# Repartitioning of the head pairs between the resident first phase and the streamed second phase, with new K/V slots, weight order and ring sizes

A Trainium2 kernel in raw Bass for eight cores, reviewed for correctness before it was run.

## The reference

~~~python
import numpy as np
import jax
import jax.numpy as jnp
def _softmax(x, axis=-1):
    return jax.nn.softmax(x, axis=axis)
def _gelu(x):
    return jax.nn.gelu(x, approximate=True)
def _silu(x):
    return jax.nn.silu(x)
def _sigmoid(x):
    return jax.nn.sigmoid(x)
def _layernorm(x, axis=-1, eps=1e-5):
    m = jnp.mean(x, axis=axis, keepdims=True)
    v = jnp.var(x, axis=axis, keepdims=True)
    return (x - m) / jnp.sqrt(v + eps)
def _scatter_add(tgt, idx, src, axis=0):
    return tgt.at[idx].add(src)
def _segment_sum(src, seg, n):
    return jax.ops.segment_sum(src, seg, n)
kernel_name = 'mk_seq_postln_d1_jaxref_1024_42c891'
def setup_inputs(seed: int = 0):
    np.random.seed(seed)
    _w = jnp.asarray
    def _L0_attn_setup():
        import jax, jax.numpy as jnp
        import numpy as np
        D_MODEL = 1024
        NUM_HEADS = 16
        HEAD_DIM = D_MODEL // NUM_HEADS
        B, L = (2, 2048)
        key = jax.random.key(seed)
        k1, k2, k3 = jax.random.split(key, 3)
        x = jax.random.normal(k1, (B, L, D_MODEL), dtype=jnp.float32)
        w_qkv = jax.random.normal(k2, (D_MODEL, 3 * D_MODEL), dtype=jnp.float32) / np.sqrt(D_MODEL)
        w_out = jax.random.normal(k3, (D_MODEL, D_MODEL), dtype=jnp.float32) / np.sqrt(D_MODEL)
        return {'x': x, 'w_qkv': w_qkv, 'w_out': w_out}
    _L0_attn_in = _L0_attn_setup()
    def _L0_ffn_setup():
        import jax, jax.numpy as jnp
        import numpy as np
        EPS = 1e-08
        def _ternary_linear(x, w):
            alpha = jnp.mean(jnp.abs(w))
            w_t = jnp.sign(w) * (jnp.abs(w) > 0.5 * alpha).astype(w.dtype)
            w_q = w + jax.lax.stop_gradient(w_t - w)
            d = x.shape[-1]
            rms = jnp.sqrt(jnp.sum(x * x, axis=-1, keepdims=True)) / jnp.sqrt(jnp.asarray(d, x.dtype))
            x_norm = x / (rms + EPS)
            return jnp.einsum('bsd,fd->bsf', x_norm, w_q)
        key = jax.random.key(seed)
        k1, k2, k3 = jax.random.split(key, 3)
        d_model, d_ff = (1024, 4096)
        B, S = (4, 4096)
        x = jax.random.normal(k1, (B, S, d_model), dtype=jnp.float32)
        w_up = jax.random.normal(k2, (d_ff, d_model), dtype=jnp.float32) * 0.02
        w_down = jax.random.normal(k3, (d_model, d_ff), dtype=jnp.float32) * 0.02
        return {'x': x, 'w_up': w_up, 'w_down': w_down}
    _L0_ffn_in = _L0_ffn_setup()
    _d = {
        "L0_attn_x": _L0_attn_in["x"],
        "L0_attn_w_qkv": _L0_attn_in["w_qkv"],
        "L0_attn_w_out": _L0_attn_in["w_out"],
        "L0_ffn_w_up": _L0_ffn_in["w_up"],
        "L0_ffn_w_down": _L0_ffn_in["w_down"],
    }
    _x0 = _d["L0_attn_x"]
    _d["L0_attn_x"] = jax.random.normal(jax.random.fold_in(jax.random.key(seed), 1), (8, 4096, 1024), dtype=_x0.dtype)
    del _x0
    return _d
def reference(L0_attn_x, L0_attn_w_qkv, L0_attn_w_out, L0_ffn_w_up, L0_ffn_w_down):
    def _L0_attn_ref(x, w_qkv, w_out):
        import jax, jax.numpy as jnp
        import numpy as np
        D_MODEL = 1024
        NUM_HEADS = 16
        HEAD_DIM = D_MODEL // NUM_HEADS
        B, L = (2, 2048)
        Bx, Lx, _ = x.shape
        qkv = (x @ w_qkv).reshape(Bx, Lx, 3, NUM_HEADS, HEAD_DIM)
        q = jnp.transpose(qkv[:, :, 0], (0, 2, 1, 3))
        k = jnp.transpose(qkv[:, :, 1], (0, 2, 1, 3))
        v = jnp.transpose(qkv[:, :, 2], (0, 2, 1, 3))
        scores = jnp.einsum('bhqd,bhkd->bhqk', q, k) / np.sqrt(HEAD_DIM).astype(np.float32)
        causal = jnp.triu(jnp.ones((Lx, Lx), dtype=bool), k=1)
        scores = jnp.where(causal, jnp.finfo(scores.dtype).min, scores)
        attn = jax.nn.softmax(scores, axis=-1)
        out = jnp.einsum('bhqk,bhkd->bhqd', attn, v)
        out = jnp.transpose(out, (0, 2, 1, 3)).reshape(Bx, Lx, D_MODEL)
        return out @ w_out
    def _L0_ffn_ref(x, w_up, w_down):
        import jax, jax.numpy as jnp
        import numpy as np
        EPS = 1e-08
        def _ternary_linear(x, w):
            alpha = jnp.mean(jnp.abs(w))
            w_t = jnp.sign(w) * (jnp.abs(w) > 0.5 * alpha).astype(w.dtype)
            w_q = w + jax.lax.stop_gradient(w_t - w)
            d = x.shape[-1]
            rms = jnp.sqrt(jnp.sum(x * x, axis=-1, keepdims=True)) / jnp.sqrt(jnp.asarray(d, x.dtype))
            x_norm = x / (rms + EPS)
            return jnp.einsum('bsd,fd->bsf', x_norm, w_q)
        h = jax.nn.gelu(_ternary_linear(x, w_up), approximate=False)
        return _ternary_linear(h, w_down)
    x = L0_attn_x
    x = _layernorm(x + _L0_attn_ref(x, L0_attn_w_qkv, L0_attn_w_out), axis=-1)
    x = _layernorm(x + _L0_ffn_ref(x, L0_ffn_w_up, L0_ffn_w_down), axis=-1)
    return x
~~~

## The kernel before

This version passed the check below.

~~~python
from collections import deque
from contextlib import ExitStack
import ml_dtypes
import numpy as np
import concourse.bass as bass
import concourse.mybir as mybir
from concourse.bass_utils import run_bass_kernel_spmd
F32 = mybir.dt.float32
BF16 = mybir.dt.bfloat16
FP8 = mybir.dt.float8e4
AF = mybir.ActivationFunctionType
ALU = mybir.AluOpType
AX = mybir.AxisListType
S = 4096
D = 1024
H = 16
FF = 4096
NP = 8
NCH = 8
NT = 32
NFB = 32
G1 = 4
G2 = NP - G1
EPS_LN = 1e-5
EPS_RMS = 1e-8
NSLOT = 3
KV_SLOT = {0: 0, 1: 1, 2: 2, 3: 0, 6: 1, 7: 2}
STREAM = (4, 5)
NKV = 7
W_ORDER = [0, 1, 2, 4, 3, 5, 6, 7]
ORDER2 = [4, 6, 5, 7]
UP_SLOT = 0
MM512, MM256, MM128 = 216.0, 112.0, 58.0
QKV_NS = 16 * MM512 + 32 * MM128
class Lane:
    def __init__(self, name):
        self.name = name
        self.items = []
        self.count = 0
        self.passed = {}
    def after(self, *tokens):
        for tok in tokens:
            if tok is not None and self.passed.get(tok[0], 0) < tok[1]:
                self.passed[tok[0]] = tok[1]
                self.items.append(["wait", tok, None, None])
    def put(self, op, *args, **kw):
        self.items.append([op, args, kw, None])
    def done(self):
        self.count += 1
        self.items[-1][3] = (self.name, 1)
        return (self.name, self.count)
    def dma(self, ring, out, in_):
        sem, val = ring.take()
        self.items.append(["dma_start", (out, in_), {}, (sem, 16)])
        return (sem, val)
    def play(self, ops, wait_ge, sems):
        for op, args, kw, inc in self.items:
            if op == "wait":
                wait_ge(sems[args[0]], args[1])
            else:
                ins = ops[op](*args, **kw)
                if inc is not None:
                    ins.then_inc(sems[inc[0]], inc[1])
class Ring:
    def __init__(self, name, size):
        self.names = [f"q_{name}{i}" for i in range(size)]
        self.n = 0
    def take(self):
        k, turn = self.n % len(self.names), self.n // len(self.names) + 1
        self.n += 1
        return (self.names[k], 16 * turn)
    def newest(self):
        size = len(self.names)
        return [(self.names[k], 16 * ((self.n - 1 - k) // size + 1))
                for k in range(min(size, self.n))]
class Banks:
    def __init__(self, tensors):
        self.tensors = tensors
        self.free = [None] * len(tensors)
        self.order = deque(range(len(tensors)))
    def take(self):
        k = self.order.popleft()
        return k, self.tensors[k]
    def give(self, k, token):
        self.free[k] = token
        self.order.append(k)
class Work:
    def __init__(self):
        self.gens = deque()
        self.credit = 0.0
        self.done = 0.0
        self.total = 0.0
        self.later = []
    def add(self, *gens):
        self.gens.extend(gens)
    def left(self):
        return max(self.total - self.done, 0.0)
    def defer(self, pieces, fn):
        self.later.append([pieces, fn])
    def tick(self, n=1):
        for item in self.later:
            item[0] -= n
        due = [fn for left, fn in self.later if left <= 0]
        self.later = [item for item in self.later if item[0] > 0]
        for fn in due:
            fn()
    def step(self):
        while self.gens:
            try:
                cost = next(self.gens[0])
                self.done += cost
                self.tick()
                return cost
            except StopIteration:
                self.gens.popleft()
        return None
    def pull(self, ns):
        self.credit += ns
        while self.credit > 0:
            cost = self.step()
            if cost is None:
                self.credit = 0.0
                return
            self.credit -= cost
    def finish(self):
        while self.step() is not None:
            pass
        while self.later:
            self.tick()
        self.credit = 0.0
def woven(main, every, *small):
    small = deque(small)
    for n, cost in enumerate(main):
        yield cost
        if n % every == every - 1 and small:
            yield from small.popleft()
    for gen in small:
        yield from gen
def build_program():
    nc = bass.Bass("TRN2", target_bir_lowering=False)
    x_h = nc.dram_tensor("x", [S, D], F32, kind="ExternalInput")
    xt_h = nc.dram_tensor("xt", [NCH, 128, 8 * 512], F32, kind="ExternalInput")
    wqkv_h = nc.dram_tensor("w_qkv", [NP, 3, 128, 1024], F32,
                            kind="ExternalInput")
    wout_h = nc.dram_tensor("w_out", [D, D], F32, kind="ExternalInput")
    wup_h = nc.dram_tensor("w_up", [NFB, 128, 1024], F32, kind="ExternalInput")
    wdn_h = nc.dram_tensor("w_down", [NFB, 128, 1024], F32,
                           kind="ExternalInput")
    out_h = nc.dram_tensor("out", [S, D], F32, kind="ExternalOutput")
    att_h = nc.dram_tensor("att_s", [S, 128 * G1], BF16)
    q_h = nc.dram_tensor("q_s", [G2, 128, S], BF16)
    kv_h = nc.dram_tensor("kv_s", [len(STREAM), NCH, 128, 1032], BF16)
    wup8_h = nc.dram_tensor("wup8_s", [128, NFB * 1024], FP8)
    wdn8_h = nc.dram_tensor("wdn8_s", [128, NFB * 1024], FP8)
    bf = ml_dtypes.bfloat16
    idn_h = nc.inline_tensor(np.eye(128, dtype=bf), "idn")
    tri_h = nc.inline_tensor(np.triu(np.ones((128, 128), np.float32)).astype(bf),
                             "tri")
    blk_np = np.zeros((128, 128), np.float32)
    blk_np[0:64, 0:64] = 1.0
    blk_np[64:128, 64:128] = 1.0
    blk_h = nc.inline_tensor(blk_np.astype(bf), "blk")
    o64_h = nc.inline_tensor(np.full((128, 128), 1.0 / 64.0, np.float32)
                             .astype(bf), "o64")
    onef_h = nc.inline_tensor(np.ones((128, 128), np.float32), "onef")
    pw_h = nc.inline_tensor(np.tile(np.array([[0.5, -0.5, -1.0]],
                                             np.float32), (128, 1)), "pw")
    ctx = ExitStack()
    def sb(stack, name, shape, dtype):
        return stack.enter_context(nc.sbuf_tensor(name, shape, dtype))
    idn = sb(ctx, "idn_s", [128, 128], BF16)
    tri = sb(ctx, "tri_s", [128, 128], BF16)
    blk = sb(ctx, "blk_s", [128, 128], BF16)
    o64 = sb(ctx, "o64_s", [128, 128], BF16)
    onef = sb(ctx, "onef_s", [128, 128], F32)
    pw = sb(ctx, "pw_s", [128, 3], F32)
    def power(k, n):
        return bass.AP(pw, k, [[3, 128], [0, n]])
    aas = sb(ctx, "aas", [128, 128], F32)
    thr = sb(ctx, "thr", [128, 8], F32)
    bias = sb(ctx, "bias", [128, 64], F32)
    nrm = sb(ctx, "nrm", [128, 4, 4], F32)
    nrb = sb(ctx, "nrb", [128, 4, 2], BF16)
    kmx = sb(ctx, "kmx", [128, 64], F32)
    rec = sb(ctx, "rec", [128, 2, 8], F32)
    st = sb(ctx, "st", [128, 4, 20], F32)
    st2 = sb(ctx, "st2", [128, 4, 16], F32)
    rr = sb(ctx, "rr", [128, 2, 8], F32)
    kt = sb(ctx, "kt", [128, NSLOT, S], BF16)
    vs = sb(ctx, "vs", [128, NSLOT, NT, 130], BF16)
    kv = sb(ctx, "kv", [128, NKV, 1032], BF16)
    NPB = 5
    pb = sb(ctx, "pb", [128, NPB, 2, 512], BF16)
    qs = sb(ctx, "qs", [128, 2, G2, 512], BF16)
    atto = sb(ctx, "atto", [128, 4, D], BF16)
    one = ExitStack()
    xT = sb(one, "xT", [128, NCH, 8, 512], BF16)
    qt = sb(one, "qt", [128, 2, S], BF16)
    wq = sb(one, "wq", [128, 2, 3, 8, 128], BF16)
    wr = sb(one, "wr", [128, 3, 1024], F32)
    wneg = sb(one, "wneg", [128, 1024], BF16)
    wter = sb(one, "wter", [128, 2, 1024], FP8)
    qst = sb(one, "qst", [128, 2, 512], BF16)
    sqb = sb(one, "sqb", [128, 2, 512], BF16)
    ast = sb(one, "ast", [128, 2, 4, 128], BF16)
    one.close()
    two = ExitStack()
    wo = sb(two, "wo", [128, 8, D], BF16)
    wupa = sb(two, "wupa", [128, 16, 8, 128], FP8)
    wdn8 = sb(two, "wdn8", [128, NFB, 1024], FP8)
    hT = sb(two, "hT", [128, NFB, 256], BF16)
    aT = sb(two, "aT", [128, 8, 512], BF16)
    xnT = sb(two, "xnT", [128, 8, 256], BF16)
    yb = sb(two, "yb", [128, 4, D], F32)
    xn = sb(two, "xn", [128, 2, D], BF16)
    acc = sb(two, "acc", [128, 512], F32)
    hsq = sb(two, "hsq", [128, 512], F32)
    kt8 = kt.bitcast(FP8)
    vs8 = vs.bitcast(FP8)
    def wup_block(fb, ch):
        if fb < 16:
            return wupa[:, fb, ch, :]
        if fb < 24:
            return bass.AP(kt8, 2 * UP_SLOT * S + 1024 * (fb - 16) + 128 * ch,
                           [[2 * NSLOT * S, 128], [1, 128]])
        return bass.AP(vs8, 2 * UP_SLOT * NT * 130 + 1024 * (fb - 24)
                       + 128 * ch, [[2 * NSLOT * NT * 130, 128], [1, 128]])
    sc = [ctx.enter_context(nc.psum_tensor(f"sc{i}", [128, 2, 512], F32))
          for i in range(2)]
    pv = ctx.enter_context(nc.psum_tensor("pv", [128, 2, 512], F32))
    mm = [ctx.enter_context(nc.psum_tensor(f"mm{i}", [128, 512], F32))
          for i in range(2)]
    mmb = [m.bitcast(BF16) for m in mm]
    banks = Banks(mm)
    T, V, A, G, Y = (Lane(n) for n in ("t", "v", "a", "g", "y"))
    rings = {n: Ring(n, k) for n, k in dict(
        c=1, x=16, wq=6, qst=2, ast=2, wr=3, wter=2, qs=2, att=1, wo=2,
        w8=8, xr=4, out=4, kvs=2, kv=NKV).items()}
    for dst, src in ((idn, idn_h), (tri, tri_h), (blk, blk_h), (o64, o64_h),
                     (onef, onef_h), (pw, pw_h)):
        ctok = Y.dma(rings["c"], dst[:], src[:])
    w_tok, x_tok, w_last = {}, {}, {}
    def load_w(n, *parts):
        p = W_ORDER[n]
        if n >= 2:
            G.after(w_last[W_ORDER[n - 2]])
        for part in parts:
            w_tok[p, part] = G.dma(
                rings["wq"], wq[:, n % 2, part],
                wqkv_h[p, part].rearrange("p (c n) -> p c n", n=128))
    def load_x(c, half):
        x_tok[c, half] = G.dma(
            rings["x"], xT[:, c, 4 * half:4 * half + 4],
            xt_h[c, :, 2048 * half:2048 * half + 2048]
            .rearrange("p (c n) -> p c n", n=512))
    load_w(0, 1)
    load_x(0, 0)
    load_x(0, 1)
    load_w(0, 0, 2)
    load_w(1, 1, 0, 2)
    for c in range(1, NCH):
        for half in range(2):
            load_x(c, half)
    V.put("memset", bass.AP(kv, 576, [[NKV * 1032, 128], [1032, NKV],
                                      [65, 8]]), 1.0)
    V.put("memset", bass.AP(vs, 64, [[NSLOT * NT * 130, 128],
                                     [65, NSLOT * NT * 2]]), 1.0)
    ones_tok = V.done()
    q_tok, k_tok, v_tok, b_tok, qs_tok = {}, {}, {}, {}, {}
    att_end = {}
    kv_free = {}
    def evict(k, tq, out, in_, *more):
        V.after(tq, *more)
        V.put("tensor_copy", out, in_)
        tok = V.done()
        banks.give(k, tok)
        return tok
    def qkv(p, c):
        n = W_ORDER.index(p)
        w = wq[:, n % 2]
        if p in STREAM:
            ki = rings["kvs"].n % 2
            kdst = kv[:, ki, 0:512]
            vdst = bass.AP(kv, 1032 * ki + 512,
                           [[NKV * 1032, 128], [130, 4], [65, 2], [1, 64]])
            k_busy, v_busy = [kvs_free[ki], ksq_done[ki]], [kvs_free[ki]]
        else:
            slot = KV_SLOT[p]
            kdst = kt[:, slot, 512 * c:512 * c + 512]
            vdst = bass.AP(vs, (slot * NT + 4 * c) * 130,
                           [[NSLOT * NT * 130, 128], [130, 4], [65, 2],
                            [1, 64]])
            k_busy = v_busy = [kv_free.get(slot)]
        def gemm(part):
            k, bank = banks.take()
            T.after(w_tok[p, part], banks.free[k])
            for ch in range(8):
                T.after(x_tok[c, ch // 4])
                T.put("matmul", bank[:], w[:, part, ch, :], xT[:, c, ch, :],
                      start=(ch == 0), stop=(ch == 7))
                if ch % 2 and ch < 7:
                    yield 2 * MM512
            gemm_out.append((k, bank, T.done()))
        gemm_out = []
        yield from gemm(1)
        k, bank, tq = gemm_out.pop()
        k_tok[p, c] = evict(k, tq, kdst, bank[:], *k_busy)
        G.after(k_tok[p, c], nrm_free[0])
        G.put("tensor_tensor", sqb[:, 0], kdst, kdst, ALU.mult)
        sk = G.done()
        if p in STREAM:
            ksq_done[ki] = sk
        work.defer(6, lambda: norm(p, c, 0, sk))
        yield 2 * MM512
        yield from gemm(0)
        k, bank, tq = gemm_out.pop()
        if p < G1:
            qdst = qt[:, p % 2, 512 * c:512 * c + 512]
            q_tok[p, c] = evict(k, tq, qdst, bank[:], att_end.get(p - 2))
        else:
            i = rings["qst"].n % 2
            qdst = qst[:, i]
            q_tok[p, c] = evict(k, tq, qdst, bank[:], qst_free[i],
                                qsq_done[i])
            Y.after(q_tok[p, c])
            qs_tok[p, c] = Y.dma(rings["qst"],
                                 q_h[p - G1, :, 512 * c:512 * c + 512], qdst)
        G.after(q_tok[p, c], nrm_free[1])
        G.put("tensor_tensor", sqb[:, 1], qdst, qdst, ALU.mult)
        sq = G.done()
        if p >= G1:
            qst_free[i] = qs_tok[p, c]
            qsq_done[i] = sq
        work.defer(6, lambda: norm(p, c, 1, sq))
        yield 2 * MM512
        k, bank = banks.take()
        T.after(w_tok[p, 2], banks.free[k])
        for t4 in range(4):
            for ch in range(8):
                T.put("matmul", bank[:, 128 * t4:128 * t4 + 128],
                      xT[:, c, ch, 128 * t4:128 * t4 + 128],
                      w[:, 2, ch, :], start=(ch == 0), stop=(ch == 7))
            if t4 < 3:
                yield 8 * MM128
        tq = T.done()
        if c == NCH - 1:
            w_last[p] = tq
            if n + 2 < NP:
                load_w(n + 2, 1, 0, 2)
        v_tok[p, c] = evict(
            k, tq, vdst, bank[:].rearrange("p (t h e) -> p t h e", t=4, e=64),
            ones_tok, *v_busy)
        if p in STREAM:
            Y.after(k_tok[p, c], v_tok[p, c])
            kvs_tok[p, c] = kvs_free[ki] = Y.dma(
                rings["kvs"], kv_h[STREAM.index(p), c], kv[:, ki])
        yield 8 * MM128
        if p == W_ORDER[-1]:
            free_xT(c, tq)
    def norm(p, c, which, sq):
        i = (W_ORDER.index(p) * NCH + c) % 4
        if W_ORDER.index(p) < 2:
            i = 2 * (c % 2) + W_ORDER.index(p)
        col = p * NCH + c
        k, bank = banks.take()
        T.after(sq, banks.free[k], ctok)
        T.put("matmul", bank[:], blk[:], sqb[:, which], start=True, stop=True)
        tq = nrm_free[which] = T.done()
        V.after(tq, nrm_read.get(i))
        V.put("reduce_max", nrm[:, i, which:which + 1], bank[:], axis=AX.X)
        tok = V.done()
        banks.give(k, tok)
        V.after(tok)
        if which == 0:
            if c == 0:
                V.put("tensor_copy", kmx[:, col:col + 1], nrm[:, i, 0:1])
            else:
                V.put("tensor_max", kmx[:, col:col + 1],
                      kmx[:, col - 1:col], nrm[:, i, 0:1])
            V.after(V.done())
            return
        V.put("tensor_mul", nrb[:, i, 0:1], nrm[:, i, 1:2],
              kmx[:, col:col + 1])
        both = V.done()
        work.defer(4, lambda: bound(p, c, i, both))
    def bound(p, c, i, both):
        col = p * NCH + c
        k, bank = banks.take()
        T.after(both, banks.free[k])
        T.put("matmul", bank[:, 0:1], o64[:], nrb[:, i, 0:1], start=True,
              stop=True)
        V.after(T.done())
        V.put("tensor_copy", nrm[:, i, 2:3], bank[:, 0:1])
        tok = V.done()
        banks.give(k, tok)
        G.after(tok, ctok)
        G.put("tensor_tensor", nrm[:, i, 3:4], nrm[:, i, 2:3], pw[:, 0:1],
              ALU.pow)
        G.after(G.done())
        G.put("tensor_scalar", bias[:, col:col + 1], nrm[:, i, 3:4],
              -0.125 * 1.01, 30.0, ALU.mult, ALU.add)
        b_tok[p, c] = nrm_read[i] = G.done()
    kvs_tok, kvs_free, ksq_done = {}, [None, None], [None, None]
    nrm_read = {}
    nrm_free = [None, None]
    qst_free = [None, None]
    qsq_done = [None, None]
    state = {"u": 0, "pv_free": None}
    exp_tok, pv_tok = {}, {}
    pend = deque()
    o_tok, ast_tok = {}, {}
    aT_read = {}
    def parts(c, js):
        rows = [(j, max(0, j - 4 * c), 0) for j in js]
        if len(js) == 2:
            rows[1] = (js[1], 3, -384)
        return rows
    pieces = [(p, c, k) for c in range(NCH) for p in ORDER2 if p in STREAM
              for k in range(c + 1)]
    kv_tok = {}
    def load_piece(n, *free):
        if n < len(pieces):
            p, c, k = pieces[n]
            Y.after(kvs_tok[p, k], *free)
            kv_tok[p, c, k] = Y.dma(rings["kv"], kv[:, n % NKV],
                                    kv_h[STREAM.index(p), k])
    def keys(p, c, j, h):
        if p in STREAM:
            n = pieces.index((p, c, j // 4)) % NKV
            return kv[64 * h:64 * h + 64, n,
                      128 * (j % 4):128 * (j % 4) + 128]
        return kt[64 * h:64 * h + 64, KV_SLOT[p], 128 * j:128 * j + 128]
    def values(p, c, j, h):
        if p in STREAM:
            n = pieces.index((p, c, j // 4)) % NKV
            at = 512 + 130 * (j % 4) + 65 * h
            return kv[:, n, at:at + 65]
        return vs[:, KV_SLOT[p], j, 65 * h:65 * h + 65]
    def emit_qk(p, c, js):
        u = state["u"]
        state["u"] += 1
        sct = sc[u % 2]
        pbt = u % NPB
        if p < G1:
            q = qt[:, p % 2, 512 * c:512 * c + 512]
            T.after(q_tok[p, c])
        else:
            q = qs[:, c % 2, p - G1]
            T.after(qload_tok[c])
        rows = parts(c, js)
        T.after(kv_tok[p, c, js[-1] // 4] if p in STREAM
                else k_tok[p, js[-1] // 4], exp_tok.get(u - 2))
        for j, r, shift in rows:
            for h in range(2):
                T.put("matmul", sct[:, h, 128 * r + shift:512 + shift],
                      keys(p, c, j, h), q[64 * h:64 * h + 64, 128 * r:512],
                      start=True, stop=True, tile_position=(64 * h, 0))
        tq = T.done()
        off = 0 if len(js) == 2 else 128 * rows[0][1]
        A.after(tq, pv_tok.get(u - NPB), b_tok[p, c])
        col = p * NCH + c
        A.put("activation", pb[:, pbt, :, off:512], sct[:, :, off:512],
              AF.Exp, bias=bias[:, col:col + 1], scale=0.125)
        tok = exp_tok[u] = A.done()
        if js[0] >= 4 * c:
            V.after(tok, ctok)
            n = len(js)
            m = pb[:, pbt, :, off:off + 128 * n].rearrange(
                "p h (n q) -> p h n q", q=128)
            V.put("tensor_tensor", m, m,
                  bass.AP(tri, 0, [[128, 128], [0, 2], [0, n], [1, 128]]),
                  ALU.mult)
            tok = V.done()
        pend.append((u, p, c, js, tok))
    def emit_pv():
        u, p, c, js, tok = pend.popleft()
        T.after(tok)
        if p not in STREAM:
            T.after(v_tok[p, js[-1] // 4])
        if js[0] == 0:
            T.after(state["pv_free"])
        last = {0: 4 * c, 1: 4 * c + 1, 2: 4 * c + 2, 3: 4 * c + 2}
        for j, r, shift in parts(c, js):
            for h in range(2):
                for s in range(r, 4):
                    T.put("matmul", pv[:, h, 66 * s:66 * s + 65],
                          pb[:, u % NPB, h,
                             128 * s + shift:128 * s + shift + 128],
                          values(p, c, j, h),
                          start=(j == 0 and s == 0), stop=(j == last[s]),
                          skip_group_check=True)
        pv_tok[u] = T.done()
        k = js[-1] // 4
        if p in STREAM and js[-1] == (4 * c + 2 if k == c else 4 * k + 3):
            load_piece(pieces.index((p, c, k)) + NKV, pv_tok[u])
        if js[-1] == 4 * c + 2:
            if c == NCH - 1:
                att_end[p] = pv_tok[u]
                kv_free[KV_SLOT.get(p)] = pv_tok[u]
            epilogue(p, c, pv_tok[u])
    def epilogue(p, c, tq):
        i = (p * NCH + c) % 2
        V.after(tq)
        V.put("reciprocal", rec[:, i].rearrange("p (h s) -> p h s", h=2),
              bass.AP(pv, 64, [[1024, 128], [512, 2], [66, 4]]))
        V.after(V.done())
        if p < G1:
            k = rings["ast"].n % 2
            V.after(ast_free[k])
            dst = bass.AP(ast, 512 * k, [[1024, 128], [64, 2], [128, 4],
                                         [1, 64]])
        else:
            V.after(aT_read.get(c - 1))
            dst = bass.AP(atto, 128 * p, [[4 * D, 128], [64, 2], [D, 4],
                                          [1, 64]])
        V.put("tensor_tensor", dst,
              bass.AP(pv, 0, [[1024, 128], [512, 2], [66, 4], [1, 64]]),
              bass.AP(rec, 8 * i, [[16, 128], [4, 2], [1, 4], [0, 64]]),
              ALU.mult)
        o_tok[p, c] = state["pv_free"] = V.done()
        if p < G1:
            Y.after(o_tok[p, c])
            ast_tok[p, c] = ast_free[k] = Y.dma(
                rings["ast"],
                att_h[512 * c:512 * c + 512, 128 * p:128 * p + 128]
                .rearrange("(s q) d -> q s d", q=128),
                ast[:, k])
    ast_free = [None, None]
    side_end = None
    neg_read = {}
    wr_tok = {}
    wr_read = {}
    w8_tok = {}
    def weight_tile(n):
        return wup_h[n] if n < 32 else wdn_h[n - 32]
    def fetch(n):
        if n < 128:
            Y.after(wr_read.get(n - 3))
            wr_tok[n] = Y.dma(rings["wr"], wr[:, n % 3], weight_tile(n % 64))
    def weights():
        for n in range(3):
            fetch(n)
        yield 0.0
        for n in range(64):
            V.after(wr_tok[n])
            for h in range(2):
                V.put("tensor_reduce", aas[:, 2 * n + h:2 * n + h + 1],
                      wr[:, n % 3, 512 * h:512 * h + 512], AX.X,
                      ALU.add, apply_absolute_value=True)
                wr_read[n] = V.done()
                if h == 1:
                    fetch(n + 3)
                yield 680.0
        V.after(wr_read[63])
        V.put("reduce_sum", thr[:, 0:2],
              aas[:].rearrange("p (w n) -> p w n", w=2), axis=AX.X)
        tok = V.done()
        k, bank = banks.take()
        T.after(tok, ctok, banks.free[k])
        T.put("matmul", bank[:, 0:2], onef[:], thr[:, 0:2], start=True,
              stop=True)
        tq = T.done()
        V.after(tq)
        V.put("tensor_scalar", thr[:, 2:4], bank[:, 0:2],
              0.5 / float(FF * D), None, ALU.mult)
        tok = V.done()
        banks.give(k, tok)
        V.after(tok)
        V.put("tensor_scalar", thr[:, 4:6], thr[:, 2:4], -1.0, None, ALU.mult)
        tok = V.done()
        yield 800.0
        wt_free = [None, None]
        nonlocal side_end
        for n in range(64, 128):
            t = n - 64
            up = 0 if t < 32 else 1
            V.after(wr_tok[n], tok)
            for h in range(2):
                part = wr[:, n % 3, 512 * h:512 * h + 512]
                V.after(neg_read.get(h))
                V.put("tensor_scalar", wneg[:, 512 * h:512 * h + 512], part,
                      thr[:, 4 + up:5 + up], None, ALU.is_lt)
                neg = V.done()
                yield 400.0
                V.after(neg, wt_free[t % 2])
                V.put("scalar_tensor_tensor",
                      wter[:, t % 2, 512 * h:512 * h + 512], part,
                      thr[:, 2 + up:3 + up], wneg[:, 512 * h:512 * h + 512],
                      ALU.is_gt, ALU.subtract, saturate=False)
                wr_read[n] = side_end = neg_read[h] = V.done()
                if h == 0:
                    yield 720.0
            dst = (wup8_h if t < 32 else wdn8_h)[:, 1024 * (t % 32):
                                                 1024 * (t % 32) + 1024]
            Y.after(wr_read[n])
            w8_tok[t] = wt_free[t % 2] = Y.dma(rings["wter"], dst,
                                               wter[:, t % 2])
            fetch(n + 3)
            yield 720.0
    work = Work()
    side = weights()
    side_credit = [0.0]
    def side_pull(ns):
        side_credit[0] += ns
        while side_credit[0] > 0.0:
            cost = next(side, None)
            if cost is None:
                return
            side_credit[0] -= cost
    LAG = 2
    full = sum(4 * c + 2.5 for c in range(NCH))
    fill = [(p, c) for c in range(NCH) for p in W_ORDER[:2]]
    fill += [(p, c) for p in W_ORDER[2:] for c in range(NCH)]
    qload_tok = {}
    def load_q(c):
        Y.after(*[qs_tok[p, c] for p in range(G1, NP)])
        qload_tok[c] = Y.dma(
            rings["qs"], qs[:, c % 2],
            q_h[:, :, 512 * c:512 * c + 512].rearrange("g p n -> p g n"))
    def att_units(pairs, c):
        units = [(j,) for j in range(4 * c + 1)]
        units += [(4 * c + 1, 4 * c + 3), (4 * c + 2,)]
        return [(p, c, js) for p in pairs for js in units]
    att_tok, wo_tok, w8l_tok = {}, {}, {}
    def load_att(c):
        Y.after(*[ast_tok[p, c] for p in range(G1)])
        Y.after(aT_read.get(c - 1))
        att_tok[c] = Y.dma(
            rings["att"], atto[:, :, 0:128 * G1],
            att_h[512 * c:512 * c + 512].rearrange("(s q) d -> q s d", q=128))
    xr_tok, out_tok = {}, {}
    def load_x_rows(i):
        if i < NT:
            Y.after(side_end, *rings["wter"].newest(), out_tok.get(i - 4))
            xr_tok[i] = Y.dma(rings["xr"], yb[:, i % 4],
                              x_h[128 * i:128 * i + 128, :])
    def free_xT(c, tq):
        if c < 2:
            G.after(tq)
            wo_tok[c] = G.dma(
                rings["wo"], wo[:, 4 * c:4 * c + 4, :],
                wout_h[512 * c:512 * c + 512, :]
                .rearrange("(c p) n -> p c n", p=128))
            return
        for _ in side:
            pass
        if c == 2:
            for i in range(4):
                load_x_rows(i)
        t, q = (0, c - 2) if c < 4 else (1, c - 4)
        Y.after(tq, *[w8_tok[32 * t + 8 * q + i] for i in range(8)])
        w8l_tok[t, q] = Y.dma(
            rings["w8"], bass.AP((wupa, wdn8)[t], 8192 * q,
                                 [[(16 + 16 * t) * 1024, 128], [1, 8192]]),
            (wup8_h, wdn8_h)[t][:, 8192 * q:8192 * q + 8192])
    def drain(lag, more):
        while pend and len(pend) > lag + more * (pend[0][3][0] == 0):
            emit_pv()
    side_pace = 64 * 3600.0 / (G1 * full * 0.92 - 45.0)
    work.add(*[qkv(*x) for x in fill])
    work.total = len(fill) * QKV_NS
    to_do = G1 * full + 2.5 * G2 - 1.0
    for p in range(G1):
        for c in range(NCH):
            while (p, c) not in b_tok:
                work.step()
            units = att_units([p], c)
            if p == G1 - 1 and c == NCH - 1:
                while (7, 1) not in qs_tok:
                    work.step()
                load_q(1)
                load_att(0)
                units = att_units(ORDER2, 0) + units
            elif p == G1 - 1 and c == NCH - 2:
                while (7, 0) not in b_tok:
                    work.step()
                load_q(0)
                for n in range(NKV):
                    load_piece(n, *rings["kvs"].newest())
            for unit in units:
                wide = 0.5 if unit[2] == (4 * unit[1] + 2,) else 1.0
                emit_qk(*unit)
                left = work.left()
                rate = left / max(to_do, 1.0)
                if p == 0 and c < 5:
                    rate = max(rate, 2 * QKV_NS / (4 * c + 2.5))
                to_do -= wide
                work.pull(rate * wide)
                if p > 0 or c >= 4:
                    side_pull(side_pace * wide)
                drain(LAG, 2)
    work.finish()
    Y.after(("t", T.count))
    load_q(2)
    while pend:
        emit_pv()
    for q in range(2):
        Y.after(att_end[G1 - 1], *[w8_tok[16 + 8 * q + i] for i in range(8)])
        dst = (bass.AP(kt8, 2 * UP_SLOT * S, [[2 * NSLOT * S, 128], [1, 8192]])
               if q == 0 else
               bass.AP(vs8, 2 * UP_SLOT * NT * 130,
                       [[2 * NSLOT * NT * 130, 128], [1, 8192]]))
        w8l_tok[0, 2 + q] = Y.dma(
            rings["w8"], dst,
            wup8_h[:, 8192 * (2 + q):8192 * (3 + q)])
    edge = [(ln.name, ln.count) for ln in (T, V, A, G)]
    for name in ("qst", "ast"):
        edge += rings[name].newest()
    aT_tok, proj_end, xn_tok, xn_read, xnT_tok, x1_tok = {}, {}, {}, {}, {}, {}
    up_end, gelu_tok, down_end, acc_tok, acc_read, r2_tok = ({}, {}, {}, {},
                                                             {}, {})
    def att_trans(c):
        def tile(tt):
            k, _ = banks.take()
            T.after(banks.free[k], att_tok[c], ctok,
                    *[o_tok[p, c] for p in range(G1, NP)])
            for ch in range(8):
                T.put("transpose", mmb[k][:, 128 * ch:128 * ch + 128],
                      atto[:, tt, 128 * ch:128 * ch + 128], idn[:])
            tq = T.done()
            if tt == 3:
                aT_read[c] = tq
                if c + 1 < NCH:
                    load_att(c + 1)
            aT_tok[4 * c + tt] = evict(
                k, tq, aT[:, :, 128 * tt:128 * tt + 128],
                mmb[k][:, 0:1024].rearrange("p (c n) -> p c n", n=128),
                proj_end.get(4 * c + tt - 4), w_last[7])
            yield 8 * MM128
        return [tile(tt) for tt in range(4)]
    def proj(i):
        y = yb[:, i % 4]
        s = st[:, i % 4]
        stats = []
        for h in range(2):
            k, bank = banks.take()
            T.after(banks.free[k], aT_tok[i], wo_tok[0], wo_tok[1])
            for ch in range(8):
                T.put("matmul", bank[:],
                      aT[:, ch, 128 * (i % 4):128 * (i % 4) + 128],
                      wo[:, ch, 512 * h:512 * h + 512], start=(ch == 0),
                      stop=(ch == 7))
                if ch == 3:
                    yield 4 * MM512
            tq = T.done()
            yh = y[:, 512 * h:512 * h + 512]
            V.after(tq, xr_tok[i])
            V.put("tensor_tensor", yh, bank[:], yh, ALU.add)
            tok = V.done()
            banks.give(k, tok)
            V.after(tok)
            V.put("bn_stats", s[:, 6 * h:6 * h + 6], yh)
            stats.append(V.done())
            yield 4 * MM512
        proj_end[i] = tq
        V.after(*stats)
        V.put("bn_aggr", s[:, 12:14], s[:, 0:12])
        G.after(V.done())
        G.put("tensor_scalar", s[:, 14:15], s[:, 13:14], EPS_LN, None, ALU.add)
        G.after(G.done())
        G.put("tensor_tensor", s[:, 15:17], s[:, 13:15], power(0, 2), ALU.pow)
        G.after(G.done())
        G.put("tensor_scalar", s[:, 17:18], s[:, 16:17], EPS_RMS, None,
              ALU.mult)
        G.after(G.done())
        G.put("tensor_tensor", s[:, 17:18], s[:, 17:18], s[:, 15:16], ALU.add)
        G.after(G.done())
        G.put("tensor_tensor", s[:, 18:20], s[:, 16:18], power(2, 2), ALU.pow)
        tok = G.done()
        def normed():
            V.after(tok, xn_read.get(i - 2), *edge)
            V.put("tensor_scalar", xn[:, i % 2], y, s[:, 12:13], s[:, 19:20],
                  ALU.subtract, ALU.mult)
            xn_tok[i] = V.done()
            V.after(xn_tok[i])
            V.put("tensor_scalar", y, y, s[:, 12:13], s[:, 18:19],
                  ALU.subtract, ALU.mult)
            x1_tok[i] = V.done()
        work.defer(6, normed)
    def xn_trans(i):
        while i not in xn_tok:
            work.tick()
        k, _ = banks.take()
        T.after(banks.free[k], xn_tok[i])
        for ch in range(8):
            T.put("transpose", mmb[k][:, 128 * ch:128 * ch + 128],
                  xn[:, i % 2, 128 * ch:128 * ch + 128], idn[:])
        tq = xn_read[i] = T.done()
        xnT_tok[i] = evict(
            k, tq, xnT[:, :, 128 * (i % 2):128 * (i % 2) + 128],
            mmb[k][:, 0:1024].rearrange("p (c n) -> p c n", n=128),
            up_end.get(i // 2 - 1))
        yield 8 * MM128
    def up(s):
        for g in range(16):
            k, bank = banks.take()
            T.after(banks.free[k], xnT_tok[2 * s], xnT_tok[2 * s + 1],
                    w8l_tok[0, g // 4])
            for b in range(2):
                for ch in range(8):
                    T.put("matmul", bank[:, 256 * b:256 * b + 256],
                          wup_block(2 * g + b, ch), xnT[:, ch, :],
                          start=(ch == 0), stop=(ch == 7))
            tq = T.done()
            h = hT[:, 2 * g:2 * g + 2, :].rearrange("p a n -> p (a n)")
            A.after(tq, down_end.get(2 * s - 1))
            A.put("activation", h, bank[:], AF.Gelu)
            tok = gelu_tok[s, g] = A.done()
            banks.give(k, tok)
            V.after(tok, acc_read.get(s - 1), acc_tok.get(s))
            if g == 0:
                V.put("tensor_tensor", acc[:], h, h, ALU.mult)
            else:
                V.put("tensor_tensor", hsq[:], h, h, ALU.mult)
                V.after(V.done())
                V.put("tensor_tensor", acc[:], acc[:], hsq[:], ALU.add)
            acc_tok[s] = V.done()
            if g == 15:
                V.after(acc_tok[s])
                V.put("tensor_tensor", acc[:, 0:256], acc[:, 0:256],
                      acc[:, 256:512], ALU.add)
                acc_tok[s] = V.done()
            up_end[s] = tq
            yield UP_COST
    def sums(s):
        k, bank = banks.take()
        T.after(banks.free[k], acc_tok[s])
        for t in range(2):
            T.put("matmul", bank[:, t:t + 1], acc[:, 128 * t:128 * t + 128],
                  onef[:, 0:1], start=True, stop=True)
        tq = acc_read[s] = T.done()
        r = rr[:, s % 2]
        V.after(tq)
        V.put("tensor_scalar", r[:, 0:2], bank[:, 0:2], 1.0 / FF, None,
              ALU.mult)
        tok = V.done()
        banks.give(k, tok)
        G.after(tok)
        G.put("tensor_tensor", r[:, 2:4], r[:, 0:2], power(0, 2), ALU.pow)
        G.after(G.done())
        G.put("tensor_scalar", r[:, 4:6], r[:, 2:4], EPS_RMS, None, ALU.add)
        G.after(G.done())
        G.put("tensor_tensor", r[:, 6:8], r[:, 4:6], power(2, 2), ALU.pow)
        r2_tok[s] = G.done()
        yield 60.0
    def down(i):
        s = i // 2
        y = yb[:, i % 4]
        z = st2[:, i % 4]
        stats = []
        for h in range(2):
            k, bank = banks.take()
            T.after(banks.free[k])
            for fb in range(NFB):
                T.after(gelu_tok[s, fb // 2])
                if h == 0 or fb == 0:
                    T.after(w8l_tok[1, fb // 8])
                T.put("matmul", bank[:],
                      hT[:, fb, 128 * (i % 2):128 * (i % 2) + 128],
                      wdn8[:, fb, 512 * h:512 * h + 512], start=(fb == 0),
                      stop=(fb == NFB - 1))
                if fb % 4 == 3 and fb < NFB - 1:
                    yield 4 * MM512
            tq = T.done()
            yh = y[:, 512 * h:512 * h + 512]
            V.after(tq, x1_tok[i], r2_tok[s])
            V.put("scalar_tensor_tensor", yh, bank[:],
                  rr[:, s % 2, 6 + i % 2:7 + i % 2], yh, ALU.mult, ALU.add)
            tok = V.done()
            banks.give(k, tok)
            V.after(tok)
            V.put("bn_stats", z[:, 6 * h:6 * h + 6], yh)
            stats.append(V.done())
            yield 4 * MM512
        down_end[i] = tq
        V.after(*stats)
        V.put("bn_aggr", z[:, 12:14], z[:, 0:12])
        G.after(V.done())
        G.put("tensor_scalar", z[:, 14:15], z[:, 13:14], EPS_LN, None, ALU.add)
        G.after(G.done())
        G.put("tensor_tensor", z[:, 15:16], z[:, 14:15], power(1, 1), ALU.pow)
        tok = G.done()
        def normed():
            V.after(tok)
            V.put("tensor_scalar", y, y, z[:, 12:13], z[:, 15:16],
                  ALU.subtract, ALU.mult)
            Y.after(V.done())
            out_tok[i] = Y.dma(rings["out"], out_h[128 * i:128 * i + 128, :],
                               y)
            load_x_rows(i + 4)
        work.defer(4, normed)
    UP_COST = 8 * MM256
    for s in range(2, 19):
        gens, last, total = [], [], 0.0
        half = s - 2
        prev = s - 3
        trans = []
        if s % 2 == 0 and 0 <= half < 16:
            trans = att_trans(half // 2)
            total += 32 * MM128
        if 0 <= prev < 16:
            gens.append(woven(down(2 * prev), 3, sums(prev), *trans))
            total += 60 + 64 * MM512
        else:
            gens += trans
        if 0 <= half < 16:
            gens += [proj(2 * half), proj(2 * half + 1)]
            total += 32 * MM512
            trans = [xn_trans(2 * half), xn_trans(2 * half + 1)]
            total += 16 * MM128
        else:
            trans = []
        if 0 <= prev < 16:
            gens.append(woven(down(2 * prev + 1), 5, *trans))
            total += 64 * MM512
        else:
            last = trans
        work.add(*gens)
        if 0 <= prev and half < 16:
            work.add(up(half))
            total += 10 * UP_COST
        if s < 16:
            c = s // 2
            units = att_units(ORDER2, c)
            m = len(units) // 2
            units = units[:m] if s % 2 == 0 else units[m:]
            pace = total / len(units)
            if s == 2:
                pace *= 2.0
            for n in range(0, len(units), 2):
                for unit in units[n:n + 2]:
                    emit_qk(*unit)
                work.pull(pace * len(units[n:n + 2]))
                drain(LAG, 1)
            work.pull(UP_COST)
            while pend:
                emit_pv()
            work.add(*last)
            if s % 2 == 1 and c + 2 < NCH:
                Y.after(("t", T.count))
                load_q(c + 2)
        if 0 <= half < 16 and prev < 0:
            work.add(up(half))
        work.finish()
    Y.after(*rings["out"].newest())
    sems = {ln.name: ctx.enter_context(nc.semaphore("sem_" + ln.name))
            for ln in (T, V, A, G)}
    for ring in rings.values():
        for name in ring.names:
            sems[name] = ctx.enter_context(nc.semaphore(name))
    with ctx, two, nc.Block("main") as block:
        @block.tensor
        def _(e):
            T.play({"matmul": e.matmul, "transpose": e.transpose}, e.wait_ge,
                   sems)
        @block.vector
        def _(e):
            V.play({"memset": e.memset, "tensor_copy": e.tensor_copy,
                    "tensor_tensor": e.tensor_tensor,
                    "tensor_scalar": e.tensor_scalar,
                    "scalar_tensor_tensor": e.scalar_tensor_tensor,
                    "tensor_reduce": e.tensor_reduce,
                    "reduce_max": e.reduce_max, "reduce_sum": e.reduce_sum,
                    "tensor_max": e.tensor_max, "tensor_mul": e.tensor_mul,
                    "reciprocal": e.reciprocal, "bn_stats": e.bn_stats,
                    "bn_aggr": e.bn_aggr}, e.wait_ge, sems)
        @block.scalar
        def _(e):
            A.play({"activation": e.activation}, e.wait_ge, sems)
        @block.gpsimd
        def _(e):
            G.play({"dma_start": e.dma_start,
                    "tensor_tensor": e.tensor_tensor,
                    "tensor_scalar": e.tensor_scalar}, e.wait_ge, sems)
        @block.sync
        def _(e):
            Y.play({"dma_start": e.dma_start}, e.wait_ge, sems)
    return nc
_NC_CACHE = {}
def kernel(L0_attn_x, L0_attn_w_qkv, L0_attn_w_out, L0_ffn_w_up,
           L0_ffn_w_down):
    x = np.ascontiguousarray(np.asarray(L0_attn_x, dtype=np.float32))
    wqkv = np.asarray(L0_attn_w_qkv, dtype=np.float32)
    wout = np.ascontiguousarray(np.asarray(L0_attn_w_out, dtype=np.float32))
    wup = np.asarray(L0_ffn_w_up, dtype=np.float32)
    wdn = np.asarray(L0_ffn_w_down, dtype=np.float32)
    B = x.shape[0]
    xt = np.ascontiguousarray(
        x.reshape(B, NCH, 512, 8, 128).transpose(0, 1, 4, 3, 2)
    ).reshape(B, NCH, 128, 8 * 512)
    wqkv = np.ascontiguousarray(
        wqkv.reshape(8, 128, 3, NP, 128).transpose(3, 2, 1, 0, 4)
    ).reshape(NP, 3, 128, 1024)
    wup = np.ascontiguousarray(
        wup.reshape(NFB, 128, 8, 128).transpose(0, 3, 2, 1)
    ).reshape(NFB, 128, 1024)
    wdn = np.ascontiguousarray(wdn.T).reshape(NFB, 128, 1024)
    if "nc" not in _NC_CACHE:
        _NC_CACHE["nc"] = build_program()
    nc = _NC_CACHE["nc"]
    in_maps = [{"x": x[b], "xt": xt[b], "w_qkv": wqkv, "w_out": wout,
                "w_up": wup, "w_down": wdn} for b in range(B)]
    res = run_bass_kernel_spmd(nc, in_maps, core_ids=list(range(B)))
    out = np.stack([np.asarray(res.results[b]["out"]) for b in range(B)],
                   axis=0)
    return out.astype(np.float32)
~~~

## The change

The change moves one head pair out of the first attention phase. Three pairs (0, 1, 2) are now computed with resident queries, and five (3 to 7) run beside the projection and FFN work. Pairs 3, 4 and 5 have their K and V spilled to DRAM and streamed back through a six-piece ring, while 6 and 7 take over the resident slots of pairs 0 and 1. Slot 2 becomes the home of the second half of the ternary up weights. The aim is a better balance of tensor and scalar work between the two phases at the same SBUF footprint.

~~~diff
--- before.py
+++ after.py
@@ -18,19 +18,19 @@
 NP = 8
 NCH = 8
 NT = 32
 NFB = 32
-G1 = 4
+G1 = 3
 G2 = NP - G1
 EPS_LN = 1e-5
 EPS_RMS = 1e-8
 NSLOT = 3
-KV_SLOT = {0: 0, 1: 1, 2: 2, 3: 0, 6: 1, 7: 2}
-STREAM = (4, 5)
-NKV = 7
-W_ORDER = [0, 1, 2, 4, 3, 5, 6, 7]
-ORDER2 = [4, 6, 5, 7]
-UP_SLOT = 0
+KV_SLOT = {0: 0, 1: 1, 2: 2, 6: 0, 7: 1}
+STREAM = (3, 4, 5)
+NKV = 6
+W_ORDER = [0, 1, 3, 2, 4, 5, 6, 7]
+ORDER2 = [3, 6, 4, 7, 5]
+UP_SLOT = 2
 MM512, MM256, MM128 = 216.0, 112.0, 58.0
 QKV_NS = 16 * MM512 + 32 * MM128
 class Lane:
     def __init__(self, name):
~~~

## The check

The check is the build for the chip, then a run in the instruction-level simulator with its race detector on. The run must end, and the outputs must be finite and agree with the reference within bounds. The ways it can end:

A. it passes
B. a data race: two accesses to the same memory (SBUF, PSUM or DRAM) that nothing orders, a PSUM bank conflict among them
C. a semaphore race: a wait that different increments can meet, or an increment or clear that is not ordered with a wait and can change what the wait sees
D. deadlock or hang: instructions wait on each other for ever, whether the build finds the cycle, the simulator stops, or the run times out
E. NaN or inf turns up in an output or on the way
F. wrong values: finite, but they differ from the reference by more than the check allows
G. a read of memory that was never written or still holds another tile's data, or an access out of bounds
H. the build refuses the kernel: no space, an operand or instruction that the hardware rules do not allow, or a check of the builder such as low-precision accumulation
I. the chip stops the program with an error

## The review, before the run

**SBUF space.** `kv` shrinks by 2064 bytes per partition (7 to 6 pieces). `qs` grows by 2048 (G2 4 to 5). The total falls slightly from a layout that already fitted. The `one`/`two` overlay is unchanged: `wo`, `wupa` and `wdn8` over `xT`, `hT` over `qt`, `yb` over `wr`/`wneg`/`wter`. Semaphores drop by one.

**Deadlock.** Every `after` takes a token already emitted, so no cycle can form. The open risks are `.get()` lookups that return None and dictionary misses.

**`qt` reuse.** Pair 2 overwrites pair 0's half, with `att_end.get(p - 2)`. QKV jobs run at about 64/407.5 per attention unit, plus the early boost. Roughly 24 jobs are emitted when pair 0's 132 units end. Pair 2 is jobs 24 to 31, so its writes come after pair 0's reads. Even with a None token, the GEMM token `tq` follows those QK matmuls in TensorE order.

**`kt`/`vs` slots.** Pair 6 (slot 0) starts at job 48 and pair 7 (slot 1) at job 56. About 43 jobs are out when pair 1 ends, so `kv_free[0]` and `kv_free[1]` are set by then. The forced `work.step()` loops that reach pair 7 occur only under `p == G1 - 1`. The ones columns survive because `vdst` skips them.

**UP_SLOT = 2.** Only pair 2 uses slot 2, and the load waits on `att_end[G1 - 1]`, now pair 2. The `kt8` range is 16384..24576 of 24576. The `vs8` range is 16640..24832 of 24960. Both are in bounds.

**Staging in `kv`.** Pairs 3, 4 and 5 all precede 6 and 7 in `W_ORDER`, so staging is over when `load_piece` starts at pair 2, chunk 6. That loop waits on `rings["kvs"].newest()`. GpSimd's square reads are covered through the norm matmul and the later `q_tok[7, 0]` wait on the sync queue.

**Piece ring.** `pieces` filters ORDER2 to 3, 4, 5, which matches consumption. Piece n+6 is loaded after the last PV of piece n. A piece has at least three units and PV trails QK by at most about five, so `kv_tok` exists before its QK. The `kv` ring is also six long, so each semaphore's previous DMA was awaited by TensorE before reuse.

**Query and attention spill.** `q_h` has five groups, indexed `p - G1`; `load_q` waits for all five. `att_h` is 384 wide and `load_att` fills columns 0..383 of `atto`. Epilogues of pairs 3 to 7 fill 384..1023, leaving nothing unwritten.

**Least trusted: the phase-two split.** Each chunk now has 5(4c+3) units, so `m` cuts inside pair 4. `pv` is used by nothing else and `pend` is flushed, so the accumulation continues correctly. An odd unit count is handled by the slice `units[n:n+2]`.

The sharper point is `V.after(aT_read.get(c - 1))`. The first pair's epilogue overwrites `atto`, so the fourth transpose tile must already be emitted. That tile comes after 15 down steps, `sums` and three tiles: 12960 + 60 + 1392 = 14412 ns of about 46364. That is 31% of the half, whereas the first pair now ends at 40% instead of 50%.

For c=2, m=27 and the pace is 1717 ns. The tile is emitted by unit 10, and the epilogue of the 11-unit pair comes later still. For c=7, the pace is 602 ns: unit 24 against 31. At s=2 the transposes lead the queue and land in the first pull. The margin is smaller but holds.

**`pb` depth.** At most four units are pending when a QK is emitted, so `pv_tok.get(u - NPB)` is set. The odd tail does not worsen this.

**Weights side work.** The new pace ends it near pair 2, chunk 6. `free_xT` exhausts the generator anyway before using `w8_tok`.

**Numerics.** All pairs still use bf16 Q, K and V and the same bias bound, so results should match the passing version.

A 0.91, B 0.03, C 0.01, D 0.01, E 0.005, F 0.015, G 0.01, H 0.005, I 0.005

Forecast: A.

## The result

The version passed the check. It also gave the right result on a Trainium2 chip.

## An earlier try

An earlier version of this change failed with a data race:

~~~text
RaceCondition: Single-core race (core 0)
WRITE(qt) without proper synchronization with prior op READ(qt) which is PE instruction #2500, but this WRITE is only synchronized with PE instructions through #2491.
Prior Instruction I-2912 :  PE Matmult out=[dt.float32@sc0_set+128:[[1024, 128], [1, 384]]] in=[dt.bfloat16@qt_set+3712:[[8192, 64], [1, 384]], dt.bfloat16@kt_set+3712:[[12288, 64], [1, 128]]] start_tensor_calc=True stop_tensor_calc=True tile_size=(64, 128) tile_position=(0, 0) 
Current Instruction I-24270 : DVE TensorCopy out=[dt.bfloat16@qt_set+3584:[[8192, 128], [1, 512]]] in=[dt.float32@mm0_set:[[512, 128], [1, 512]]]  update:S[sem_v]++1
~~~

From that version to this one:

~~~diff
--- before.py
+++ after.py
@@ -27,7 +27,7 @@
 KV_SLOT = {0: 0, 1: 1, 2: 2, 6: 0, 7: 1}
 STREAM = (3, 4, 5)
 NKV = 6
-W_ORDER = [0, 1, 2, 3, 4, 5, 6, 7]
+W_ORDER = [0, 1, 3, 2, 4, 5, 6, 7]
 ORDER2 = [3, 6, 4, 7, 5]
 UP_SLOT = 2
 MM512, MM256, MM128 = 216.0, 112.0, 58.0
~~~

## Which parts matter

Each of these was run through the same check:

- the change without its part at lines 27 to 32 (from `KV_SLOT = {0: 0, 1: 1, 2: 2, 3: 0, 6: 1, 7: 2}`) of the kernel before: was refused by the build ("AssertionError: ran out of SBUF while allocating tensor hsq (dt.float32[128, 512]); need 2048B, have 0B (base=229344, top=229344) /   line 999, in kernel: _NC_CACHE["nc"] = build_program() /   line 217, in build_program: hsq = sb(two, "hsq", [128, 512], F32)")

## Why

Two runs besides the pass bear on this change: an earlier try that raced, and a run with lines 27 to 32 left out that did not build.

**The half of `qt` that pair 0 hands to pair 2.** This is the place the earlier try decides. `qt[:, p % 2, ...]` gives pairs 0 and 2 the same half, and chunk c of pair 2 overwrites the columns pair 0 reads for chunk c. The eviction is `q_tok[p, c] = evict(k, tq, qdst, bank[:], att_end.get(p - 2))`. `att_end[0]` exists only once pair 0's last `emit_pv` has been emitted. Before that, `.get` yields None, `after` skips it, and only `tq` orders the write. `tq` covers an earlier pair-0 read only if that QK matmul was emitted before the last matmul of the Q GEMM.

So emission order is the protection. By count, about 1.4 jobs are forced out before the first unit (the loop on `b_tok`); the filler then runs at about two jobs per chunk for chunks 0 to 2, then at about 0.146 job per weighted unit. Roughly 23.8 jobs are out when pair 0 ends. With `W_ORDER = [0, 1, 2, 3, ...]`, chunk 7 of pair 2 is job 23, and its Q eviction falls about 7/12 into that job, before pair 0 is finished.

The tool message matches. The write is at `qt_set+3584`, chunk 7 of half 0. The read is at `qt_set+3712` against `kt_set+3712`, which is key tile 29, in the wide unit `(29, 31)`. That is the last unit but one of pair 0's chunk 7. The write was ordered only through PE #2491, and the read is #2500.

The passing order puts pair 3 third. With G1 = 3, pair 3 sends Q through `qst` and K/V through staging, so it takes over none of pair 0's `qt`, `kt` or `vs`. Pair 2 becomes jobs 24 to 31, and its chunk 7 comes almost eight jobs after pair 0's last read.

The old version also ran pair 2 as jobs 16 to 23 and passed. It had G1 = 4, so `to_do` was 537 instead of 407.5 and the filler was slower: by the same count about 20 jobs were out when pair 0 ended. Lowering G1 sped up the filler and used up that margin.

**SBUF.** `qs` grows by 2 × 512 × 2 = 2048 bytes per partition. NKV 7 → 6 returns 1032 × 2 = 2064. With lines 27 to 32 left out, the build ran out at `hsq`, "need 2048B, have 0B". Alignment aside, the 2064 bytes returned exceed the 2048 that `hsq` still needed by 16.

**K/V slots.** Pair 6 (job 48 on) takes slot 0 and pair 7 (job 56 on) takes slot 1. Pair 1 ends at about job 43, so `kv_free.get(slot)` holds a real token. Slot 2 passes to the up weights only after `Y.after(att_end[G1 - 1], ...)`, which now names pair 2, its only tenant. Leaving `UP_SLOT = 0` would aim that load at pair 6's slot while the second phase still reads it (not run).

**`atto`.** Pair 3's epilogue waits on `aT_read.get(c - 1)`, again possibly None. The first of five pairs ends at about 40% of a half, while the last transpose tile of the previous chunk is emitted by about 31%. This too rests on pacing.

**Not settled.** The left-out part contains six assignments together and stops at the build, so it does not show what KV_SLOT, STREAM, ORDER2 or UP_SLOT each contribute at run time. The job counts are estimates from the pacing formula; no run printed them.

## On a chip

The result states that this version also gave the right result on a Trainium2 chip, so correctness was observed there. Nothing shown tells how often it was run or how fast it was; that the ordering holds at other engine timings rests on the semaphore waits and the emission order in the code.

## The review in hindsight

The forecast was right, and the step that decided it was the right one: "Roughly 24 jobs are emitted when pair 0's 132 units end. Pair 2 is jobs 24 to 31, so its writes come after pair 0's reads." It also named the mechanism, "`.get()` lookups that return None", and saw that `tq` is the remaining protection. The earlier try failed exactly where this count turns the other way.

Three points could have been sharper. "132 units" is the weighted total; `att_units` gives 4c + 3 units per chunk, 136 in all.

The review compared about 24 with 24 and so made the margin look like nothing. Reads and writes collide only chunk by chunk, since both use `512 * c`. The tight pair is chunk 7, job 31 against about 23.8, which is a wide margin.

It also gave its least trust to the phase-two split and gave `qt` one paragraph. Asking why `W_ORDER` moved pair 3 ahead of pair 2 would have shown, from `att_end.get(p - 2)` and the larger rate under G1 = 3, that the `qt` handover was the place this change put at risk.

The SBUF balance, 2064 freed against 2048 used, was correct, and the left-out run confirms that the reduction was needed.

## What to carry to other kernels

When a schedule takes its wait tokens with `.get()`, a missing token is a missing wait, and the emission order then decides what the remaining waits cover. After any change to pacing or to how work is split, recount for each reused buffer region which job writes it and which unit last reads it, at the trip where the two come closest. Add up the bytes per partition of every array whose size depends on the changed constant: here a gain of 2048 bytes in one array needed the 2064 bytes released by another.
